# A change to a kernel

A Trainium2 kernel in Tile for eight cores. Each change is traced through the code before it is run; then its result is given, and at the end why.

## The inputs

From the reference program:

~~~python
kernel_name = 'mk_macaron_d1_jaxref_r4_a3cb0b'
~~~

The reference program's inputs, by name, type and shape, before any split over the cores:

~~~text
L0_attn_x: bfloat16 [2, 2048, 256]
L0_attn_Wq: bfloat16 [256, 256]
L0_attn_bq: bfloat16 [256]
L0_attn_Wk: bfloat16 [256, 1024]
L0_attn_bk: bfloat16 [1024]
L0_attn_Wv: bfloat16 [256, 1024]
L0_attn_bv: bfloat16 [1024]
L0_attn_Wo: bfloat16 [1024, 256]
L0_attn_bo: bfloat16 [256]
L0_attn_Wc: bfloat16 [16, 64]
L0_ffn_W_r: bfloat16 [256, 256]
L0_ffn_W_k: bfloat16 [256, 256]
L0_ffn_W_v: bfloat16 [256, 256]
L0_ffn_mu_r: bfloat16 [256]
L0_ffn_mu_k: bfloat16 [256]
~~~

## The kernel

This version passes the check below.

~~~python
import numpy as np
from concourse import bass, mybir
bf16 = mybir.dt.bfloat16
f32 = mybir.dt.float32
AF = mybir.ActivationFunctionType
OP = mybir.AluOpType
ALL = ("core_a", "core_b", "hbm")
G8 = [list(range(8))]
EPS = 1e-5
def input_shard_spec():
    return {
        "L0_attn_x": ("core_a", None, None),
        "L0_attn_Wq": (None, ALL),
        "L0_attn_bq": (ALL,),
        "L0_attn_Wk": (None, ALL),
        "L0_attn_bk": (ALL,),
        "L0_attn_Wv": (None, ALL),
    }
def _select_table():
    t = np.zeros((8, 32, 8), np.float32)
    for c in range(8):
        b, r = divmod(c, 4)
        for i in range(4):
            k = 4 * i + r - 1
            if k >= 0:
                t[c, k, i] = 1.0
                t[c, 8 * (k // 4) + 4 * b + k % 4, 4 + i] = 1.0
    return t
def kernel(tc, ins, outs):
    nc = tc.nc
    x = ins["L0_attn_x"]
    W = {k: ins["L0_ffn_W_" + k] for k in "rkv"}
    table = nc.inline_tensor(_select_table(), name="halo_select")
    from contextlib import ExitStack
    with ExitStack() as es:
        cst = es.enter_context(tc.sbuf_pool(name="cst", bufs=1))
        sm = es.enter_context(tc.sbuf_pool(name="sm", bufs=8))
        wk = es.enter_context(tc.sbuf_pool(name="wk", bufs=4))
        pp = es.enter_context(tc.sbuf_pool(name="pp", bufs=5))
        ps_o = es.enter_context(tc.psum_pool(name="ps_o", bufs=2))
        es_x = es.enter_context(ExitStack())
        ps_x = es_x.enter_context(tc.psum_pool(name="ps_x", bufs=5))
        es.enter_context(tc.manual_schedule(engines={mybir.EngineType.PE}))
        def const(shape, dt, name):
            return cst.tile(shape, dt, name=name)
        wld = {k: const([128, 2, 256], bf16, "wld_" + k) for k in "rkv"}
        xb = const([128, 4, 256], bf16, "xb")
        xh = const([16, 256], bf16, "xh")
        sel32 = const([32, 8], f32, "sel32")
        mu4 = const([4, 128], bf16, "mu4")
        wq = const([128, 2, 32], bf16, "wq")
        wcp = const([128, 128], bf16, "wcp")
        bqp = const([128, 1], bf16, "bqp")
        bk = const([128, 1], bf16, "bk")
        wkk = const([128, 2, 128], bf16, "wkk")
        wv = const([128, 2, 128], bf16, "wv")
        wo = const([128, 8, 256], bf16, "wo")
        bvc = const([128, 8], bf16, "bvc")
        bo = const([1, 256], bf16, "bo")
        bo2 = const([1, 256], bf16, "bo2")
        one1 = const([1, 128], bf16, "one1")
        xa = [const([128, 8, 256], bf16, f"xa{i}") for i in range(4)]
        yr = [const([128, 8, 128], bf16, f"yr{i}") for i in range(4)]
        og = [const([128, 8, 256], bf16, f"og{i}") for i in range(4)]
        hal = const([32, 256], bf16, "hal")
        qT = [[const([128, 512], bf16, f"qT{b}{i}") for i in range(4)] for b in range(2)]
        kT = [[const([128, 512], bf16, f"kT{b}{i}") for i in range(4)] for b in range(2)]
        V = [[const([128, 4, 2, 65], bf16, f"v{b}{i}") for i in range(4)] for b in range(2)]
        ident = const([128, 128], bf16, "ident")
        mhalf = const([128, 4], f32, "mhalf")
        dummy = const([128, 1], f32, "dummy")
        wz = const([128, 512], bf16, "wz")
        nc.vector.memset(wz[:], 0.0)
        nc.vector.memset(ident[:], 1.0)
        nc.vector.memset(mhalf[:], -0.5)
        for b in range(2):
            for i in (1, 2, 3):
                nc.vector.memset(kT[b][i][:], 0.0)
        nc.scalar.dma_start(out=wld["k"][:], in_=W["k"].rearrange("(a p) c -> p a c", p=128))
        nc.scalar.dma_start(out=xh[:], in_=x[0].rearrange("(k p) f -> k p f", p=128)[:, 127, :])
        for z, k in enumerate("kr"):
            nc.scalar.dma_start(out=mu4[2 * z:2 * z + 2, :], in_=ins["L0_ffn_mu_" + k].rearrange("(a p) -> a p", p=128))
        pid = nc.sync.partition_id()
        rr = nc.sync.snap(pid % 4) if hasattr(nc.sync, "snap") else pid % 4
        xv = x[0].rearrange("(i q p) f -> q p i f", i=4, q=4, p=128)
        nc.sync.dma_start(out=xb[:, 0, :], in_=xv[bass.ds(rr, 1), :, 0, :].rearrange("o p f -> (o p) f"))
        nc.sync.dma_start(out=wld["r"][:], in_=W["r"].rearrange("(a p) c -> p a c", p=128))
        nc.sync.dma_start(out=sel32[:], in_=table[bass.ds(pid, 1), :, :].rearrange("o p f -> (o p) f"))
        nc.sync.dma_start(out=wld["v"][:], in_=W["v"].rearrange("(a p) c -> p a c", p=128))
        nc.sync.dma_start(out=xb[:, 1:4, :], in_=xv[bass.ds(rr, 1), :, 1:4, :].rearrange("o p i f -> (o p) i f"))
        warm_t = ps_x.tile([128, 512], f32, tag="warm", bufs=1, name="warm")
        def warm(n, cols=512, out=None):
            for _ in range(n):
                nc.tensor.matmul((warm_t[:] if out is None else out)[:, 0:cols], lhsT=wz[:, 0:128], rhs=wz[:, 0:cols], start=True, stop=True,
                                 skip_group_check=True)
        warm(4)
        nc.gpsimd.affine_select(out=ident[:], in_=ident[:], pattern=[[-1, 128]], compare_op=OP.is_equal,
                                fill=0.0, base=0, channel_multiplier=1)
        nc.gpsimd.memset(wcp[:], 0.0)
        nc.gpsimd.memset(bqp[:], 0.0)
        wcT = const([128, 144], bf16, "wcT")
        wko = const([128, 2, 144], bf16, "wko")
        nc.gpsimd.memset(wcT[:, 128:144], 0.0)
        nc.gpsimd.memset(wko[:, :, 128:144], 0.0)
        nc.gpsimd.memset(one1[:], 1.0)
        for b in range(2):
            for i in range(4):
                nc.gpsimd.memset(V[b][i][:, :, :, 64:65], 1.0)
        nc.scalar.activation(dummy[:], mhalf[:, 0:1], AF.Exp)
        nc.sync.dma_start(out=wkk[:], in_=ins["L0_attn_Wk"].rearrange("(a p) c -> p a c", p=128))
        nc.sync.dma_start(out=wcp[16:32, 0:64], in_=ins["L0_attn_Wc"][:, :])
        nc.sync.dma_start(out=wcp[80:96, 64:128], in_=ins["L0_attn_Wc"][:, :])
        nc.sync.dma_start(out=wq[:], in_=ins["L0_attn_Wq"].rearrange("(a p) c -> p a c", p=128))
        bq_ = ins["L0_attn_bq"].rearrange("(h p o) -> h p o", h=2, o=1)
        nc.sync.dma_start(out=bqp[0:16, :], in_=bq_[0])
        nc.sync.dma_start(out=bqp[64:80, :], in_=bq_[1])
        nc.sync.dma_start(out=bk[:], in_=ins["L0_attn_bk"].rearrange("(p o) -> p o", o=1))
        nc.sync.dma_start(out=wv[:], in_=ins["L0_attn_Wv"].rearrange("(a p) c -> p a c", p=128))
        nc.sync.dma_start(out=bvc[:], in_=ins["L0_attn_bv"].rearrange("(a p) -> p a", p=128))
        nc.sync.dma_start(out=wo[:], in_=ins["L0_attn_Wo"].rearrange("(a p) c -> p a c", p=128))
        nc.sync.dma_start(out=bo[:], in_=ins["L0_attn_bo"].rearrange("(o f) -> o f", o=1))
        cc = es.enter_context(tc.collective(
            replica_groups=G8, sems=18,
            shared_outs=[t[:] for t in xa + yr + og] + [hal[:]]))
        sems = list(cc.sems)
        def bcast(dst, src, **kw):
            s = sems.pop(0)
            inc = cc.remote_dma_broadcast_einops(dst, src, remote_sem=s, **kw)
            cc.wait_inc(s, inc, acquire=[dst])
        x_open = [True]
        clock = [0.0]
        there = {}
        def arrive(i):
            there[i] = clock[0] + 3.4
        early = [True]
        def psum(shape, dt, name):
            if x_open[0]:
                return ps_x.tile(shape, dt, tag="x", name=name)
            return ps_o.tile(shape, dt, tag="o", name=name)
        def copy_out(dst, src):
            if early[0]:
                nc.scalar.copy(dst, src)
            else:
                nc.vector.tensor_copy(dst, src)
        def ln_stats(src, n, between=None):
            st = sm.tile([n, 6], f32, name="st", tag="st")
            nc.vector.bn_stats(st[:], src)
            if between is not None:
                between()
            mv = sm.tile([n, 2], f32, name="mv", tag="mv")
            nc.vector.bn_aggr(mv[:], st[:])
            ve = sm.tile([n, 1], f32, name="ve", tag="ve")
            nc.vector.tensor_scalar(ve[:], mv[:, 1:2], EPS, None, op0=OP.add)
            rs = sm.tile([n, 1], f32, name="rs", tag="rs")
            nc.gpsimd.tensor_tensor(rs[:], ve[:], mhalf[:n, 0:1], op=OP.pow)
            return mv, rs
        def ln_apply(src, dst, st):
            nc.vector.tensor_scalar(dst, src, st[0][:, 0:1], st[1][:], op0=OP.subtract, op1=OP.mult)
        def transposed(src):
            pt = psum([128, 2, 128], bf16, "ptx")
            for ct in range(2):
                nc.tensor.transpose(pt[:, ct, :], src[:, ct * 128:(ct + 1) * 128], ident[:])
            return pt
        wT = {}
        def ffn(xt, resid, out, halo=None):
            pk = psum([128, 2, 128], f32, "pk")
            for s in range(2):
                if s == 1 and halo is not None:
                    halo()
                for jt in range(2):
                    for ct in range(2):
                        nc.tensor.matmul(pk[:, jt, :], lhsT=wT["k"][s][:, ct, jt * 128:(jt + 1) * 128],
                                         rhs=xt[:, ct, 1 - s:129 - s], start=(s == 0 and jt == 0 and ct == 0),
                                         stop=(s == 1 and ct == 1), skip_group_check=True)
            rk = wk.tile([128, 2, 128], bf16, name="rk", tag="rk")
            if early[0]:
                nc.scalar.activation(rk[:], pk[:], AF.Relu)
            else:
                nc.vector.tensor_scalar(rk[:], pk[:], 0.0, None, op0=OP.max)
            if not early[0]:
                yield 0.55, 0
            pr = psum([128, 256], f32, "pr")
            n = 0
            for s in range(2):
                for ct in range(2):
                    nc.tensor.matmul(pr[:], lhsT=xt[:, ct, 1 - s:129 - s], rhs=wT["r"][s][:, ct, :],
                                     start=(n == 0), stop=(n == 3))
                    n += 1
            if early[0]:
                yield 0.8
            k2 = wk.tile([128, 2, 128], bf16, name="k2", tag="k2")
            nc.vector.tensor_tensor(k2[:], rk[:], rk[:], op=OP.mult)
            th = wk.tile([128, 256], f32, name="th", tag="th")
            nc.scalar.activation(th[:], pr[:], AF.Tanh, scale=0.5)
            if not early[0]:
                yield 0.55, 1.0
            pv = psum([128, 256], f32, "pv")
            for jt in range(2):
                nc.tensor.matmul(pv[:], lhsT=k2[:, jt, :], rhs=wT["v"][:, jt, :], start=(jt == 0), stop=(jt == 1))
            if early[0]:
                yield 0.3
            u = wk.tile([128, 256], f32, name="u", tag="u")
            nc.vector.scalar_tensor_tensor(u[:], th[:], 1.0, pv[:], op0=OP.add, op1=OP.mult)
            nc.vector.tensor_tensor(out, u[:], resid, op=OP.add)
        xnh = const([16, 256], bf16, "xnh")
        xt1 = [const([128, 2, 129], bf16, f"xt1_{i}") for i in range(4)]
        x1 = [const([128, 256], f32, f"x1_{i}") for i in range(4)]
        def stage1(i, st=None):
            if st is None:
                st = ln_stats(xb[:, i, :], 128)
                yield 0
            xn = wk.tile([128, 256], bf16, name="xn", tag="xn")
            ln_apply(xb[:, i, :], xn[:], st)
            pt = transposed(xn)
            if early[0]:
                yield 0.1
            (nc.vector.tensor_copy if i == 0 else copy_out)(xt1[i][:, :, 1:129], pt[:])
            yield 0.1, 0.8
            yield from ffn(xt1[i], xb[:, i, :], x1[i][:])
            st = ln_stats(x1[i][:], 128)
            if early[0]:
                yield 0
            else:
                yield 0.3, 2.3, 1.7
            xn2 = wk.tile([128, 256], bf16, name="xn2", tag="xn")
            ln_apply(x1[i][:], xn2[:], st)
            if not early[0]:
                yield 0, 0.6, 0.4
            pt = transposed(xn2)
            if early[0]:
                yield 0.1
            xs = wk.tile([128, 2, 128], bf16, name="xs", tag="xs")
            copy_out(xs[:], pt[:])
            bcast(xa[i][:], xs[:].rearrange("p a t -> p (a t)"), repeat="R p f -> S p R f")
            arrive(i)
        sel = const([32, 8], bf16, "sel")
        muf = const([128, 2, 2], f32, "muf")
        omu = const([128, 2, 2], f32, "omu")
        wT["v"] = const([128, 2, 256], bf16, "wvT")
        for k in "kr":
            wT[k] = (const([128, 2, 256], bf16, f"w{k}T1"), const([128, 2, 256], bf16, f"w{k}T2"))
        def weight_t(k):
            pt = ps_x.tile([128, 2, 256], bf16, tag="x", name="pt")
            for ct in range(2):
                for dt_ in range(2):
                    nc.tensor.transpose(pt[:, ct, dt_ * 128:(dt_ + 1) * 128],
                                        wld[k][:, dt_, ct * 128:(ct + 1) * 128], ident[:])
            return pt
        es_d = ExitStack()
        es_d.enter_context(tc.manual_schedule(engines={mybir.EngineType.PE, mybir.EngineType.DVE}))
        if True:
            ptk = weight_t("k")
            pm = ps_x.tile([128, 4], bf16, tag="x", name="pm")
            nc.tensor.transpose(pm[:], mu4[:], ident[0:4, 0:4])
            def mixing():
                nc.vector.tensor_copy(muf[:].rearrange("p a b -> p (a b)"), pm[:])
                nc.vector.tensor_scalar(omu[:], muf[:], -1.0, 1.0, op0=OP.mult, op1=OP.add)
            sth = ln_stats(xh[:], 16)
            st0 = ln_stats(xb[:, 0, :], 128, mixing)
            s1 = [stage1(i, None if i else st0) for i in range(4)]
            for s, m_ in ((0, muf), (1, omu)):
                for ct in range(2):
                    nc.scalar.activation(wT["k"][s][:, ct, :], ptk[:, ct, :], AF.Copy, scale=m_[:, 0, ct:ct + 1])
            warm(1)
            ptr = weight_t("r")
            for ct in range(2):
                nc.scalar.activation(wT["r"][1][:, ct, :], ptr[:, ct, :], AF.Copy, scale=omu[:, 1, ct:ct + 1])
            nc.vector.tensor_copy(sel[:], sel32[:])
            ln_apply(xh[:], xnh[:], sth)
            ph = ps_x.tile([128, 2, 4], f32, tag="x", name="ph")
            for ct in range(2):
                nc.tensor.matmul(ph[:, ct, :], lhsT=xnh[:, ct * 128:(ct + 1) * 128], rhs=sel[0:16, 0:4],
                                 start=True, stop=True)
            warm(1, 256)
            next(s1[0])
            for i in range(4):
                nc.vector.tensor_copy(xt1[i][:, :, 0:1], ph[:, :, i:i + 1])
            next(s1[0])
            ptv = weight_t("v")
            nc.scalar.mul(wT["v"][:], ptv[:], 0.25)
            nc.vector.tensor_tensor(wT["r"][0][:], ptr[:], muf[:, 1, :].unsqueeze(2).to_broadcast([128, 2, 256]), op=OP.mult)
        next(s1[1])
        next(s1[0])
        next(s1[0])
        wkT = const([128, 2, 128], bf16, "wkT")
        wcomb = const([128, 2, 128], bf16, "wcomb")
        bcomb = const([128, 1], f32, "bcomb")
        bkc = const([128, 1], f32, "bkc")
        def prep_q():
            pq = psum([128, 3, 128], bf16, "pq")
            for ct in range(2):
                nc.tensor.transpose(pq[:, ct, :], wkk[:, ct, :], ident[:])
            nc.tensor.transpose(pq[:, 2, :], wcp[:], ident[:])
            nc.scalar.copy(wkT[:], pq[:, 0:2, :])
            nc.scalar.copy(wcT[:, 0:128], pq[:, 2, :])
            yield
            pw = psum([128, 2, 128], f32, "pw")
            for ct in range(2):
                nc.tensor.matmul(pw[:, ct, :], lhsT=wkT[:, ct, :], rhs=wcT[:, 0:128], start=True, stop=True)
            nc.scalar.copy(wko[:, :, 0:128], pw[:])
            pb = psum([128, 2], f32, "pb")
            for s_ in range(2):
                nc.tensor.matmul(pb[:, s_:s_ + 1], lhsT=wcT[:, 16 * s_:16 * s_ + 128], rhs=bk[:], start=True, stop=True)
            nc.scalar.copy(wcomb[:], pw[:])
            nc.gpsimd.tensor_copy(wcomb[:].rearrange("p a (h d) -> p a h d", h=2)[:, :, :, 0:16],
                                  wq[:].rearrange("p a (h d) -> p a h d", h=2))
            nc.scalar.activation(bcomb[:], pb[:, 0:1], AF.Identity, bias=bqp[:])
            nc.scalar.copy(bkc[:], pb[:, 1:2])
        Y = [const([128, 8, 128], bf16, f"Y{i}") for i in range(4)]
        rec = const([128, 2, 8, 4], f32, "rec")
        def project(b, i):
            if not x_open[0]:
                while i not in there:
                    yield 0, 0.5
                if there[i] > clock[0]:
                    yield 0, there[i] - clock[0]
            xv_ = xa[i][:].rearrange("p r (a t) -> p a r t", a=2)
            halves = ((0, 2), (2, 4)) if (b, i) == (0, 0) else ((0, 4),)
            for z0, z1 in halves:
                zs = slice(128 * z0, 128 * z1)
                p_ = psum([128, 128 * (z1 - z0)], f32, "pqk")
                for ct in range(2):
                    nc.tensor.matmul(p_[:], lhsT=wcomb[:, ct, :], rhs=xv_[:, ct, 4 * b + z0:4 * b + z1, :],
                                     start=(ct == 0), stop=(ct == 1))
                nc.vector.tensor_scalar(qT[b][i][:, zs], p_[:], bcomb[:], None, op0=OP.add)
                if i == 0:
                    p_ = psum([128, 128 * (z1 - z0)], f32, "pk0")
                    for ct in range(2):
                        nc.tensor.matmul(p_[:], lhsT=wko[:, ct, 16:144], rhs=xv_[:, ct, 4 * b + z0:4 * b + z1, :],
                                         start=(ct == 0), stop=(ct == 1))
                    nc.scalar.activation(kT[b][i][:, zs], p_[:], AF.Identity, bias=bkc[:])
            if i == 0:
                yield 1.06, 0
            else:
                nc.sync.dma_start(out=kT[b][i][0:80, :], in_=qT[b][i][16:96, :])
                yield 0.55, 0, 0.7
            p_ = psum([128, 4, 128], f32, "pvv")
            for q in range(4):
                for ct in range(2):
                    nc.tensor.matmul(p_[:, q, :], lhsT=xv_[:, ct, 4 * b + q, :], rhs=wv[:, ct, :],
                                     start=(ct == 0), stop=(ct == 1))
            (nc.scalar.copy if i == 0 else nc.vector.tensor_copy)(
                V[b][i][:, :, :, 0:64], p_[:].rearrange("p q (h l) -> p q h l", h=2))
            yield 0.55, 0, 0.6
        def fold_bv():
            pb = psum([1, 256], f32, "pbo")
            for kt in range(8):
                nc.tensor.matmul(pb[:], lhsT=bvc[:, kt:kt + 1], rhs=wo[:, kt, :], start=(kt == 0), stop=(kt == 7))
            bof = const([1, 256], f32, "bof")
            nc.vector.tensor_tensor(bof[:], pb[:], bo[:], op=OP.add)
            nc.gpsimd.tensor_copy(bo[:], bof[:])
            nc.gpsimd.tensor_tensor(bo2[:], bof[:], bo[:], op=OP.subtract)
            yield 1.1, 0
        def out_proj(po, yT, kts=range(8)):
            for kt in kts:
                nc.tensor.matmul(po[:], lhsT=yT[:, kt, :], rhs=wo[:, kt, :], start=(kt == 0), stop=False)
            if kts[-1] == 7:
                nc.tensor.matmul(po[:], lhsT=one1[:], rhs=bo[:], start=False, stop=False)
                nc.tensor.matmul(po[:], lhsT=one1[:], rhs=bo2[:], start=False, stop=True)
        def finalize(i):
            tail = i == 3
            yT = wk.tile([128, 8, 128], bf16, name="yT", tag="yT")
            if tail:
                pts = [psum([128, 4, 128], bf16, "pty") for _ in range(2)]
                for z in range(2):
                    for kt in range(4):
                        nc.tensor.transpose(pts[z][:, kt, :], yr[i][:, 4 * z + kt, :], ident[:])
                nc.scalar.copy(yT[:, 0:4, :], pts[0][:])
                nc.vector.tensor_copy(yT[:, 4:8, :], pts[1][:])
                warm(3, 256, tail_t)
            else:
                for z in range(2):
                    if z:
                        yield 0.35, 0.3
                    pt = psum([128, 4, 128], bf16, "pty")
                    for kt in range(4):
                        nc.tensor.transpose(pt[:, kt, :], yr[i][:, 4 * z + kt, :], ident[:])
                    nc.vector.tensor_copy(yT[:, 4 * z:4 * z + 4, :], pt[:])
            yield 0.35, 0.9
            po = psum([128, 256], f32, "po")
            if tail:
                out_proj(po, yT)
            else:
                for z in range(3):
                    if z:
                        yield 0.45, 0, 0, True
                    out_proj(po, yT, [(0, 1, 2), (3, 4, 5), (6, 7)][z])
            x2 = wk.tile([128, 256], f32, name="x2", tag="x2")
            nc.vector.tensor_tensor(x2[:], po[:], x1[i][:], op=OP.add)
            st = ln_stats(x2[:], 128)
            if tail:
                warm(10, 256, tail_t)
            else:
                yield 0.45, 2.0, 1.0
            xn3 = wk.tile([128, 256], bf16, name="xn3", tag="xn3")
            ln_apply(x2[:], xn3[:], st)
            bcast(hal[8 * i:8 * i + 8, :], xn3[127:128, :], repeat="R p f -> S (R p) f")
            sent = clock[0]
            yield 0, 1.0, 0.4
            pt = transposed(xn3)
            xt = wk.tile([128, 2, 129], bf16, name="xt3", tag="xt3")
            copy_out(xt[:, :, 1:129], pt[:])
            if tail:
                warm(2, 256, tail_t)
            yield 0.2, 1.5
            def halo():
                ph = psum([128, 2, 1], f32, "ph3")
                n = 8 * (i + 1)
                for ct in range(2):
                    nc.tensor.matmul(ph[:, ct, :], lhsT=hal[0:n, ct * 128:(ct + 1) * 128],
                                     rhs=sel[0:n, 4 + i:5 + i], start=True, stop=True)
                nc.vector.tensor_copy(xt[:, :, 0:1], ph[:])
                if tail:
                    warm(4, 256, tail_t)
            ob = wk.tile([128, 256], bf16, name="ob", tag="ob")
            if not tail:
                while clock[0] < sent + 3.4:
                    yield 0, sent + 3.4 - clock[0], 0
                halo()
                yield 0.05, 0.6
            yield from ffn(xt, x2[:], ob[:], halo=halo if tail else None)
            for z in range(2 if tail else 1):
                ps = slice(64 * z, 64 * z + 64) if tail else slice(0, 128)
                bcast(og[i][ps, :, :], ob[ps, :], repeat="R p f -> S p R f")
                for b in range(2):
                    (nc.scalar if tail and b else nc.sync).dma_start(
                        out=outs[0][b, 512 * i:512 * i + 512, :].rearrange("(r p) f -> p r f", p=128)[ps],
                        in_=og[i][ps, 4 * b:4 * b + 4, :])
        steps = [(b, g, p) for i in range(4) for b in range(2) for g in (2 * i, 2 * i + 1)
                 for p in [g] + list(range(g))]
        S_t, P_t, acc_t = {}, {}, {}
        def qk(t):
            b, g, p = steps[t]
            S = S_t[t] = ps_s.tile([128, 2, 512], f32, tag="S", name="S")
            for kt in range(2):
                d = 128 if (p == g and kt == 1) else 0
                ki, kq = divmod(2 * p + kt, 4)
                for h in range(2):
                    hs = slice(64 * h, 64 * h + 64)
                    nc.tensor.matmul(S[:, h, 256 * kt:256 * kt + 256 - d],
                                     lhsT=kT[b][ki][hs, kq * 128:(kq + 1) * 128],
                                     rhs=qT[b][g // 2][hs, 256 * (g % 2) + d:256 * (g % 2) + 256],
                                     start=True, stop=True)
        def softexp(t):
            b, g, p = steps[t]
            S = S_t.pop(t)
            P = P_t[t] = pp.tile([128, 2, 512], bf16, tag="P", name="P")
            n = 384 if p == g else 512
            nc.scalar.activation(P[:, :, 0:n], S[:, :, 0:n], AF.Exp, scale=0.125)
            if p == g:
                Pd = P[:].rearrange("p h (k c) -> p h k c", k=2)[:, :, :, 0:128]
                nc.gpsimd.affine_select(out=Pd, in_=Pd, pattern=[[0, 2], [0, 2], [1, 128]], compare_op=OP.is_ge,
                                        fill=0.0, base=0, channel_multiplier=-1)
        units = [(b, g) for i in range(4) for b in range(2) for g in (2 * i, 2 * i + 1)]
        whole = set(units[:4] + units[-1:])
        def av(t):
            b, g, p = steps[t]
            P = P_t.pop(t)
            first, last = p == g, p == (g - 1 if g else 0)
            full = (b, g) in whole
            if first:
                z0 = units.index((b, g)) % 2
                acc_t[(b, g)] = [ps_a.tile([128, 2, 2, 65], f32, tag=f"acc{z}", name=f"acc{z}")
                                 for z in ([z0] if full else [0, 1])]
            acc = acc_t[(b, g)]
            for kt in range(2):
                ki, kq = divmod(2 * p + kt, 4)
                for h in range(2):
                    for qb in range(2):
                        if first and kt == 1 and qb == 0:
                            continue
                        col = 256 * kt + 128 * qb - (128 if first and kt == 1 else 0)
                        for z in range(len(acc)):
                            zs = slice(0, 128) if full else slice(64 * z, 64 * z + 64)
                            nc.tensor.matmul(acc[z][:, h, qb, :], lhsT=P[zs, h, col:col + 128],
                                             rhs=V[b][ki][zs, kq, h, :],
                                             start=(first and kt == 0 and h == 0 and qb == 0),
                                             stop=(last and kt == 1), skip_group_check=True)
            if last:
                if full:
                    u = acc[0]
                else:
                    lo = wk.tile([128, 2, 2, 65], f32, name="lo", tag="lo")
                    nc.vector.tensor_copy(lo[:], acc[0][:])
                    u = wk.tile([128, 2, 2, 65], f32, name="su", tag="su")
                    nc.vector.tensor_tensor(u[:], lo[:], acc[1][:], op=OP.add)
                rc = rec[:, b, g, :].rearrange("p (h q) -> p h q", h=2)
                nc.vector.reciprocal(rc, u[:, :, :, 64])
                i = g // 2
                s0 = 4 * b + 2 * (g % 2)
                nc.vector.tensor_tensor(
                    Y[i][:, s0:s0 + 2, :].rearrange("p q (h l) -> p h q l", h=2), u[:, :, :, 0:64],
                    rc.unsqueeze(3).to_broadcast([128, 2, 2, 64]), op=OP.mult)
        def hop(task):
            for c in task:
                return c
            return None
        def drain(task):
            for _ in task:
                pass
        pq_ = prep_q()
        hop(pq_)
        hop(s1[1])
        hop(s1[1])
        hop(s1[0])
        drain(pq_)
        hop(s1[1])
        hop(s1[2])
        hop(s1[1])
        hop(s1[0])
        hop(s1[0])
        hop(s1[2])
        hop(s1[1])
        hop(s1[2])
        hop(s1[2])
        hop(s1[2])
        warm(1, 256)
        proj = {(b, i): project(b, i) for i in range(4) for b in range(2)}
        hop(s1[1])
        hop(s1[1])
        hop(proj[(0, 0)])
        es_x.close()
        x_open[0] = False
        ps_s = es.enter_context(tc.psum_pool(name="ps_s", bufs=2, reuse_waits="tile"))
        ps_a = es.enter_context(tc.psum_pool(name="ps_a", bufs=1, reuse_waits="tile"))
        qk(0)
        softexp(0)
        hop(s1[2])
        hop(s1[3])
        es_d.close()
        class Task:
            def __init__(self, gen, due, ready=0.0):
                self.gen, self.due, self.ready = gen, due, ready
        first_step = {}
        for t, (b, g, p) in enumerate(steps):
            first_step.setdefault((b, g // 2), t)
        tasks = [Task(proj[(b, i)], first_step[(b, i)] - 5) for i in range(1, 4) for b in range(2)]
        tasks += [Task(s1[2], -100), Task(s1[3], first_step[(0, 3)] - 10), Task(fold_bv(), 40)]
        tasks.sort(key=lambda k: k.due)
        act_end = [0.0, 0.0]
        sends, starts = {}, {}
        def run(task):
            c = hop(task.gen)
            if c is None:
                tasks.remove(task)
                return
            cost, wait, dve, hold = c + (0, 0.5, False)[len(c) - 1:] if isinstance(c, tuple) else (c, 0, 0.5, False)
            alone[0] = task if hold else None
            clock[0] += cost + (0.22 if cost else 0)
            vec[0] = max(vec[0], clock[0]) + dve
            task.ready = clock[0] + wait
        def background(t):
            tasks.sort(key=lambda k: k.due)
            while True:
                for task in [alone[0]] if alone[0] else tasks:
                    if task.ready <= clock[0] and (clock[0] < act_end[1] and vec[0] < clock[0] + 0.7 or task.due - t < 8 and clock[0] < act_end[1] + 0.3):
                        run(task)
                        break
                else:
                    return
        held = []
        there[0] = there[1] = 0.0
        vec = [0.0]
        alone = [None]
        for t in range(len(steps)):
            b, g, p = steps[t]
            if t + 1 < len(steps):
                b1, g1, p1 = steps[t + 1]
                if p1 == g1 and g1 % 2 == 0:
                    while alone[0]:
                        run(alone[0])
                    drain(s1[g1 // 2])
                    drain(proj[(b1, g1 // 2)])
                clock[0] = max(clock[0], act_end[0])
                qk(t + 1)
                clock[0] += 0.33
            if t:
                softexp(t)
            if t == 0:
                hop(proj[(0, 0)])
                hop(proj[(1, 0)])
                clock[0] += 1.6
            act_end = [act_end[1], max(act_end[1], clock[0] - 0.33) + (0.69 if p == g else 0.91)]
            for i in sends.pop(t, ()):
                bcast(yr[i][:], Y[i][:], rearrange="R p S f -> S p R f")
                tasks.append(Task(finalize(i), [64, 72, 1000][i], clock[0] + 2.6))
            if t:
                hold = steps[t - 1][1] == steps[t - 1][2] and steps[t - 1][:2] not in whole
                if hold and t > 1:
                    background(t)
                for a_ in held + ([] if hold else [t - 1]):
                    clock[0] = max(clock[0], act_end[0] + 0.2)
                    av(a_)
                    clock[0] += 0.27
                    ub, ug, up = steps[a_]
                    if up == max(ug - 1, 0):
                        vec[0] = max(vec[0], clock[0]) + (0.45 if (ub, ug) in whole else 1.1)
                held = [t - 1] if hold else []
                if t == 1:
                    hop(proj[(1, 0)])
                    hop(proj[(0, 1)])
                    clock[0] += 1.1
                if t == 2:
                    hop(s1[2])
                    hop(s1[3])
                    early[0] = False
                    clock[0] += 0.5
                bb, gg, pp_ = steps[t - 1]
                if bb == 1 and gg % 2 == 1 and pp_ == gg - 1 and gg < 7:
                    sends[t + 2] = [gg // 2]
                if not hold and t > 1:
                    background(t)
        av(len(steps) - 1)
        bcast(yr[3][:], Y[3][:], rearrange="R p S f -> S p R f")
        tasks.sort(key=lambda k: k.due)
        for task in tasks:
            drain(task.gen)
        tail_t = ps_s.tile([128, 2, 512], f32, tag="S", name="tail_t")[:, 0, :]
        warm(10, 256, tail_t)
        early_tail = True
        drain(finalize(3))
~~~

## The check

Each version is built for the chip and then run in the instruction-level simulator with its race detector on. The run must end, and the outputs must be finite and agree with the reference within bounds. A version can fail by a data race, a semaphore race, a deadlock, NaN or inf, wrong values, a read of memory that it has not written, or a refusal by the build. The simulator fills memory that was never written with NaN and refuses most reads of bytes that still belong to an earlier tile. Tile gives a tile its slot at its first write; tiles of one tag take their slots in the order in which the code first writes them, while other ready work may be reordered; a deadlock over slots is found when the kernel is built. The race detector takes semaphore waits and drains, with what follows from them, as order. Queue order serves between TensorE's matmuls and transposes, except in the row-tile case below; on another engine it does not order a compute instruction's write after an earlier compute instruction's read, whatever the distance. It also counts as data races, when nothing orders them, two engines on one PSUM bank and 32-partition quadrant, reads included; two matmuls from different row tiles of one tiling mode into one bank and quadrant; and two Pool instructions in which different Q7 cores both read or both write the same 16 partitions, the cores being counted from each operand's start partition. A wait on an engine's compute instruction covers its earlier compute instructions. Most reads of SBUF or PSUM bytes last written under another tensor's name are refused, padding included.

## Change 1, to the kernel above

~~~diff
--- before.py
+++ after.py
@@ -208,9 +208,11 @@
         def stage1(i, st=None):
             if st is None:
                 st = ln_stats(xb[:, i, :], 128)
-                yield 0
+                yield 0, 2.0, 0.7
             xn = wk.tile([128, 256], bf16, name="xn", tag="xn")
             ln_apply(xb[:, i, :], xn[:], st)
+            if not early[0]:
+                yield 0, 0.6, 0.4
             pt = transposed(xn)
             if early[0]:
                 yield 0.1
@@ -411,7 +413,7 @@
                                      rhs=sel[0:n, 4 + i:5 + i], start=True, stop=True)
                 nc.vector.tensor_copy(xt[:, :, 0:1], ph[:])
                 if tail:
-                    warm(4, 256, tail_t)
+                    warm(2, 256, tail_t)
             ob = wk.tile([128, 256], bf16, name="ob", tag="ob")
             if not tail:
                 while clock[0] < sent + 3.4:
@@ -423,7 +425,7 @@
                 ps = slice(64 * z, 64 * z + 64) if tail else slice(0, 128)
                 bcast(og[i][ps, :, :], ob[ps, :], repeat="R p f -> S p R f")
                 for b in range(2):
-                    (nc.scalar if tail and b else nc.sync).dma_start(
+                    (nc.scalar if z else nc.sync).dma_start(
                         out=outs[0][b, 512 * i:512 * i + 512, :].rearrange("(r p) f -> p r f", p=128)[ps],
                         in_=og[i][ps, 4 * b:4 * b + 4, :])
         steps = [(b, g, p) for i in range(4) for b in range(2) for g in (2 * i, 2 * i + 1)
@@ -525,8 +527,6 @@
         ps_a = es.enter_context(tc.psum_pool(name="ps_a", bufs=1, reuse_waits="tile"))
         qk(0)
         softexp(0)
-        hop(s1[2])
-        hop(s1[3])
         es_d.close()
         class Task:
             def __init__(self, gen, due, ready=0.0):
@@ -550,6 +550,8 @@
             vec[0] = max(vec[0], clock[0]) + dve
             task.ready = clock[0] + wait
         def background(t):
+            if t > len(steps) - 4:
+                return
             tasks.sort(key=lambda k: k.due)
             while True:
                 for task in [alone[0]] if alone[0] else tasks:
@@ -578,8 +580,10 @@
                 softexp(t)
             if t == 0:
                 hop(proj[(0, 0)])
+                clock[0] += 0.55
+            if t == 1:
                 hop(proj[(1, 0)])
-                clock[0] += 1.6
+                clock[0] += 1.06
             act_end = [act_end[1], max(act_end[1], clock[0] - 0.33) + (0.69 if p == g else 0.91)]
             for i in sends.pop(t, ()):
                 bcast(yr[i][:], Y[i][:], rearrange="R p S f -> S p R f")
@@ -597,19 +601,10 @@
                         vec[0] = max(vec[0], clock[0]) + (0.45 if (ub, ug) in whole else 1.1)
                 held = [t - 1] if hold else []
                 if t == 1:
+                    early[0] = False
                     hop(proj[(1, 0)])
                     hop(proj[(0, 1)])
                     clock[0] += 1.1
-                if t == 2:
-                    hop(s1[2])
-                    hop(s1[3])
-                    early[0] = False
-                    clock[0] += 0.5
-                bb, gg, pp_ = steps[t - 1]
-                if bb == 1 and gg % 2 == 1 and pp_ == gg - 1 and gg < 7:
-                    sends[t + 2] = [gg // 2]
-                if not hold and t > 1:
-                    background(t)
         av(len(steps) - 1)
         bcast(yr[3][:], Y[3][:], rearrange="R p S f -> S p R f")
         tasks.sort(key=lambda k: k.due)
~~~

### Trace

1. The hunks in order.
 - `stage1`: a longer first yield tuple, and a new `if not early[0]: yield 0, 0.6, 0.4` between `ln_apply` and `transposed`. It touches tags `xn`, `st`, `mv`, `ve`, `rs` and psum tag `o`.
 - `halo`: tail `warm(4, ...)` becomes `warm(2, ...)` on `tail_t`.
 - Output DMA engine: `nc.scalar if z`.
 - `hop(s1[2])` and `hop(s1[3])` before `es_d.close()` are removed. This touches `pv` (`ps_x`), `u` and `x1[2]`.
 - `background` returns early for `t > len(steps) - 4`.
 - The first `hop(proj[(1, 0)])` moves from t=0 to t=1.
 - In the loop tail, `early[0] = False` moves to t=1. The t=2 hops, the assignment `sends[t + 2] = [gg // 2]` and the trailing `background(t)` go.

2. Yields in `stage1`. A bare `hop(...)` call ignores the yielded value, and `run` accepts 2-, 3- and 4-tuples: for `(0, 2.0, 0.7)`, `len(c) - 1` is 2, so the slice `(0, 0.5, False)[2:]` supplies only `hold`. The early hops number the same, because the new yield needs `early[0]` false. The s1[0] to s1[2] prefix is therefore unchanged up to the removed hops.

3. Does any psum tile live across the new yield? `xn` is an SBUF tile (4 slots), and `pt` is made after the yield and copied before the next one. No `o` slot is held while another task runs.

4. Warm-ups and DMA engines. `warm` writes only `tail_t` from `wz`, so two fewer matmuls lose no data. Both sync and scalar may start plain DMAs. The source `og[i][ps, ...]` is acquired by `cc.wait_inc(s, inc, acquire=[dst])`, whichever engine issues. That closes the hunk.

5. Removed `hop(s1[2])`. Before it, s1[2] has had five hops: stats, transposes, copy, `pk`/`pr`, `pv`. The sixth traces `scalar_tensor_tensor(u[:], th[:], 1.0, pv[:], ...)`. It is now traced from `background` or `drain(s1[2])`, after `es_x.close()` and after `qk(1)`.
 Banks: `x` holds 5 and `warm` 1, against `ps_s` 2 × 2 banks and `ps_a` 2, so `pv`'s bank is reused. Does an S or acc tile wait for a read traced later? `u` needs only `th` and `pv`, both traced already, and after `es_d.close()` the vector engine is no longer in manual order, so `u` can be scheduled ahead of the blocked matmul. How `reuse_waits="tile"` treats a read traced later is not printed, so no fault is claimed here. The old code also traced this read after the pool was closed.

6. Removed `hop(s1[3])`. That generator now starts later, from `background` or from `drain(s1[g1 // 2])` at g1=6. That drain precedes the first `qk` that needs `qT[b][3]`, and `arrive(3)` sets `there[3]` before `drain(proj[(b1, 3)])`. The wait loop `while i not in there` ends.

7. Projection shift. Steps: t=0 (0,0,0); t=1 (0,1,1); t=2 (0,1,0); t=3 (1,0,0). `proj[(1,0)]` gets its q/k hop and V hop at t=1. `qk(3)` is traced at t=2, and `drain(proj[(1, 0)])` stands before it. `V[0][0]` is filled at t=0, ahead of `av(0)` at t=1. Every read follows its writer.

8. Who fills `sends` now? It starts as `{}`; the one assignment was `sends[t + 2] = [gg // 2]`, deleted. The loop still runs `for i in sends.pop(t, ())`, which yields `()` at every t: first trip, middle trip and last. Formerly the steps with b=1 and g=1, 3, 5 each queued an entry.
 Consequently `bcast(yr[i][:], Y[i][:], ...)` and `tasks.append(Task(finalize(i), ...))` never happen for i=0, 1, 2. `background` is still called from `if hold and t > 1`, but `tasks` holds only projections, `s1[2]`, `s1[3]` and `fold_bv`. The end loop drains those same tasks.

9. What does the remaining `drain(finalize(3))` read? `yr[3]` is broadcast just before it, so that closes. Within `finalize(3)`, `bcast(hal[8 * i:8 * i + 8, :], ...)` writes only `hal[24:32]`. Then `halo` has n = 8·4 = 32 and runs `lhsT=hal[0:n, ct * 128:(ct + 1) * 128]`, reading rows 0 to 31. Rows 0 to 23 were written only by `finalize(0..2)`. No memset touches `hal`; its other mention is in `shared_outs`, which writes no data in the printed lines.
 So 24 rows of 256 bf16 are read without ever being written. The zero entries of `sel` do not hide them: 0 times NaN is NaN, and it would reach `xt[:, :, 0:1]`, `pk`, `pr` and the output.

10. Output coverage. `outs[0][b, 512*i : 512*i+512, :]` is written for i=3 only. Rows 0 to 1535 of both batches receive no DMA. These would be NaN at the comparison, later than the `hal` read.

11. Semaphores. Broadcasts fall to 4 (`xa`) + 1 (`yr[3]`) + 1 (`hal`) + 2 (`og[3]`) = 8 of 18 names. Every wait is created beside its own send on every core alike, so no wait is left without an increment. How the collective treats shared tiles that are never used is not in the printed lines.

12. Ranking. Missing `finalize(0..2)` is certain on every schedule. Its first effect is the matmul over `hal[0:32]` with 24 unwritten rows; unwritten output and NaN follow from the same deletion. The bank reuse around `pv` is only possible trouble. The forecast is a failure by a read of never-written memory, with NaN in the output as the nearest alternative label.

Verdict before the run: it reads memory that it has not written, or goes out of bounds (chance of passing: 2 in 100).

### Result

The version read memory that it had not written, or went out of bounds.

~~~text
concourse.bass_interp.WorkerFailure: Worker process crashed during simulation: 1 (exit code 1), 2 (exit code 1), 3 (exit code 1), 5 (exit code 1), 6 (exit code 1), 8 (exit code 1)
Worker 1 raised RuntimeError: Attempt to read data for sbuf tensor hal_144 (id: 36) accessed memory that's partially uninitialized
(The other workers' errors are in this exception's `raised`, and on stderr.)
~~~

## Trying a fix

Steps 8 and 9 found this fault. The message's `hal_144` is the tile `hal`, partly written because the deleted `sends[t + 2] = [gg // 2]` leaves `finalize(0)` to `finalize(2)` unqueued. A repair must queue them again and restore the regular `background(t)` turns that they need.

~~~diff
--- before.py
+++ after.py
@@ -606,4 +606,9 @@
                     hop(proj[(0, 1)])
                     clock[0] += 1.1
+                bb, gg, pp_ = steps[t - 1]
+                if bb == 1 and gg % 2 == 1 and pp_ == gg - 1 and gg < 7:
+                    sends[t + 2] = [gg // 2]
+                if not hold and t > 1:
+                    background(t)
         av(len(steps) - 1)
         bcast(yr[3][:], Y[3][:], rearrange="R p S f -> S p R f")
~~~

The three finalizers write `hal[0:24]` and their output rows again, and the 18 semaphores suffice: 4 + 4 + 4 + 5 = 17 broadcasts. The later read of `pv` beside reused PSUM banks may still cause trouble. The early return for the last steps could leave `finalize(2)` in its clock loop, which a drain cannot advance, but about 24 steps remain for it. Both risks look moderate or small. Chance of passing: 77 in 100.

The patched version passed the check.

The run confirms that queueing the finalizers again closes the read of `hal`; on a chip the patched version was not run. The patch cures the fault and keeps the change's other hunks, its last-step cutoff in `background` included. No run tested whether the finalizers need the restored `background(t)` turns, nor the forecast's roughly 24 remaining steps as a bound. The simulator found no trouble with the later `pv` read. The code shows no other place to mend.

## Why change 1 failed

The rule is the check's own: a version can fail by a read of memory that it has not written, and the matmul's read of `hal` is such a read. Before the change, `finalize(0)` to `finalize(2)` were queued and ran to their end before `finalize(3)`, so every row had a writer.

A chip would be harmed (not run): `outs` rows 0 to 1535 of each batch get no DMA. Besides, `_select_table` gives cores 0 and 4, in the column that `finalize(3)` uses, a 1.0 on rows 19 and 23 respectively, both unwritten.

The trace in hindsight. Step 8 decided it and step 9 carried it to the read; both hold. So do the 8 broadcasts of step 11 (4 + 1 + 1 + 2) and the five earlier hops of `s1[2]` in step 5. Step 10's missing output rows are real in the failing version; the patched version writes them.

Steps 5 and 11 left doubts on unprinted behaviour: `reuse_waits="tile"` with a later-traced read, and unused shared tiles. The patched version keeps the removed `s1[2]` hops out and passes, which settles the first for the check; it uses all shared tiles, so the second stays open.

To carry over. When a scheduling change deletes lines at the end of a loop body, look for a dictionary or queue whose only filler was among them, and list which buffers the work it launched used to write for later readers.
